# A change to a kernel

A Trainium2 kernel in raw Bass. Each change is traced through the code before it is run; then its result is given, and at the end why.

## The inputs

The reference program's inputs, by name, type and shape:

~~~text
x: float32 [8, 512, 256]
cond_8: float32 [8, 8]
L0_cond_skill_gate: float32 [8, 256, 1024]
L0_cond_skill_up: float32 [8, 256, 1024]
L0_cond_skill_down: float32 [8, 1024, 256]
L0_cond_shared_gate: float32 [256, 1024]
L0_cond_shared_up: float32 [256, 1024]
L0_cond_shared_down: float32 [1024, 256]
L1_cond_W_base: float32 [256, 256]
L1_cond_b_base: float32 [256]
L1_cond_As: float32 [8, 16, 256]
L1_cond_Bs: float32 [8, 256, 16]
~~~

## The kernel

This version passes the check below. Parts that the changes do not touch are left out, as marked.

~~~python
from contextlib import ExitStack
import concourse.bass as bass
from concourse import mybir
ALU = mybir.AluOpType
ACT = mybir.ActivationFunctionType
AX_X = mybir.AxisListType.X
F32 = mybir.dt.float32
F32R = mybir.dt.float32r
U32 = mybir.dt.uint32
P = 128
TOP_K = 2
MOE_SCALE = 1.0 / 12
LORA_SCALE = 32.0 / 16
GATE, UP = 0, 1
S2, S3, S4, S1, A11, A22, A12 = range(7)
B11, B21, B22, T1, T2, T3, T4 = range(7)
A21, B12 = S1, T1
BLOCKS_A = [[A11, A12], [A21, A22]]
BLOCKS_B = [[B11, B12], [B21, B22]]
PRODUCTS = [(0, A11, B11, True), (2, S1, T1, True), (3, S3, T3, True), (1, S2, T2, True),
            (0, A12, B21, False), (2, S4, B22, False), (3, A22, T4, False)]
NP = len(PRODUCTS)
BANKS = [0, 2, 3, 1]
def cond_resid_kernel(nc, x, cond, skill_gate, skill_up, skill_down, shared_gate, shared_up,
                      shared_down, w_base, b_base, lora_a, lora_b, out):
    B, S, H = x.shape
    E, _, I = skill_gate.shape
    R = lora_a.shape[1]
    HC = H // P
    IC = I // P
    PAIRS = IC // 2
    PW = 2 * P
    TT = S // P
    K = TOP_K * IC
    Q = B // 2
    NU = Q * PAIRS
    assert HC == 2 and TT == 4 and E * R == P and H == 256 and S == 512 and E == 8
    assert PAIRS == 4 and Q == 4
    L1_STEP = 6
    CONST_STEP = 3
    BW_STEP = 5
    COEF_STEP = 13
    FOLD_STEP = 12
    W_EFF_STEP = 13
    W_EFF_LO_STEP = 14
    X_STEP = 12
    X_FIRST_STEP = 6
    X1_LO_STEP = 4
    TURN_STEP = 7
    SEVEN = [1, 2, 4, 5, 7]
    FIRST_SEVEN = SEVEN[2:]
    WHOLE_FIRST = len(SEVEN) - len(FIRST_SEVEN)
    NS = len(SEVEN)
    HS = S // 2
    with ExitStack() as ctx:
        def sb(name, shape, dt=F32):
            return ctx.enter_context(nc.sbuf_tensor(name, shape, dt))
        def psum(name):
            return ctx.enter_context(nc.psum_tensor(name, [P, 512], F32))
        def sem(name):
            return ctx.enter_context(nc.semaphore(name))
# ... lines 62 to 96 left out
        xt_dram = nc.dram_tensor("xt_scratch", [B, P, HC * S], F32, kind="Internal").ap()
        sh_dram = nc.dram_tensor("sh_scratch", [B, P, HC * S], F32, kind="Internal").ap()
        rights_dram = nc.dram_tensor("rights_scratch", [B - 1, P, 2 * NP * HS], F32, kind="Internal").ap()
        LO = 2 * NP * P
        def left(j, hl, part, n):
            at = hl * LO + (part * NP + n) * P
            return wide[:, j, at:at + P]
        def lefts(j, hl, parts, n0, n1):
            v = wide[:, j, hl * LO:(hl + 1) * LO].rearrange("p (g n c) -> p g n c", g=2, n=NP)
            return v[:, parts, n0:n1, :]
        def left_c(hl, part, c):
            at = hl * LO + (part * NP + S1 + 2 * c) * P
            return wide[:, 0, at:at + 2 * P]
        def shared_down_of(hl, j, p, m):
            at = ((hl * PAIRS + j) * 2 + p) * H + m * P
            return sh_dn[:, at:at + P]
        def shared_down_pair(hl, j):
            at = (hl * PAIRS + j) * 2 * H
            return sh_dn[:, at:at + 2 * H]
        def right(q, hl, n):
            at = (hl * NP + n) * S
            return xc[q % 2][:, at:at + S]
        def xt(r, c):
            at = (r * HC + c) * S
            return xbuf[:, at:at + S]
        def xh(c, h):
            return xbuf[:, 0:4 * S].rearrange("p (r c h t) -> p r c h t", r=2, c=HC, h=2)[:, :, c, h, :]
        def both(v):
            return v.rearrange("p (r t) -> p r t", r=2)
# ... lines 126 to 135 left out
        def raw_gu(slot):
            return raw[slot][:, 0:4 * PW]
        def raw_dn(slot):
            return raw[slot][:, 4 * PW:6 * PW]
        def raw4(j):
            return raw[j % 2][:, 0:4 * PW].rearrange("p (g n c) -> p g n c", g=2, n=4)
        def raw_part(slot, part):
            return raw[slot][:, part * 2 * PW:(part + 1) * 2 * PW].rearrange("p (c i) -> p c i", c=HC)
        EX = 6 * PW
        GROUP = 3 * PW
        def groups(v):
            return v.rearrange("p (g n) -> p g n", g=2)
        def routed_part(slot, part):
            return groups(raw[slot])[:, part, 0:2 * PW].rearrange("p (c i) -> p c i", c=HC)
        def ex_all(hl, j):
            return wide[:, j, hl * EX:(hl + 1) * EX]
        def gu_of(v):
            return groups(v)[:, :, 0:2 * PW]
        def dn_of(v):
            return groups(v)[:, :, 2 * PW:GROUP]
        def but_a21(v):
            return groups(v)[:, :, P:GROUP]
        def ex_gu(hl, j, part, c, p):
            at = hl * EX + part * GROUP + c * PW + p * P
            return wide[:, j, at:at + P]
        def ex_dn(hl, j, p, m):
            at = hl * EX + p * GROUP + 2 * PW + m * P
            return wide[:, j, at:at + P]
        def sums_x(par, hl):
            if par == 0:
                return xc[0][:, 4096 + hl * 1024:4096 + (hl + 1) * 1024]
            return sh_dn[:, 2048 + hl * 1024:2048 + (hl + 1) * 1024]
        def sums_x_all(par):
            return xc[0][:, 4096:6144] if par == 0 else sh_dn[:, 2048:4096]
        def sums_w(par, n_s, hl):
            at = 2048 + (par + n_s) % 2 * 2048 + hl * 1024
            return xc[1][:, at:at + 1024].rearrange("p (g n c) -> p g n c", g=2, n=4)
        def ex_left(par, n_s, hl, part, n):
            if n in (S1, S2, S3, S4):
                return sums_w(par, n_s, hl)[:, part, n, :]
            c, p = {A11: (0, 1), A12: (1, 1), A22: (1, 0)}[n]
            return ex_gu(hl, SEVEN[n_s] % PAIRS, part, c, p)
        def ex_right(par, hl, n):
            if n in (T1, T2, T3, T4):
                return sums_x(par, hl)[:, (n - T1) * HS:(n - T1 + 1) * HS]
            at = {B11: 0, B21: S, B22: S + HS}[n]
            return x_cur(par, hl)[:, at:at + HS]
        def x_cur(par, hl):
            return xc[0][:, par * 2048 + hl * 1024:par * 2048 + (hl + 1) * 1024]
# ... lines 185 to 260 left out
        sh_inner_ready = sem("sh_inner_ready")
        acc1_out = sem("acc1_out")
        routed = sem("routed")
        experts_known = sem("experts_known")
# ... lines 265 to 311 left out
        FIRST = [0, 2, 1, 3]
        FIRST_DONE = [[0, 4, 1, 5], [2, 6, 3, 7]]
        def nth(u, t):
            return 4 * u + (FIRST[t] if u == 0 else t) + 1
        def blocks(u, part, t):
            return (FIRST_DONE[part][t] if u == 0 else 8 * u + 4 * part + t) + 1
        def matrix_no(u, part):
            return 2 * (u - PAIRS) + part
        def products(u, part, n):
            return 8 * PAIRS + NP * matrix_no(u, part) + n + 1
        def rights(q, n):
            return 4 if q == 0 else 4 + NP * (q - 1) + n
        LEFT_BLOCKS = [3, 4, 6, 8]
        LEFT_SUMS = [5, 7, 9, 10]
        LAST_PARTS = [(c, slice(h * S // 2, (h + 1) * S // 2)) for c in range(2) for h in range(2)]
        SPLIT_FIRST = {0: 2, 2: 3, 5: 4, 7: 5, 8: 6, 10: 7, 12: 8, 14: 9}
        SPLIT_LATER = {0: 2, 6: 4, 7: 5, 8: 6, 10: 7, 12: 8, 14: 9}
        SUMS_FIRST = {4: 2, 7: 3, 10: 4, 13: 5}
        SUMS_LATER = {0: 1, 4: 2, 10: 4, 13: 5}
        def sevens_of(first):
            return FIRST_SEVEN if first else SEVEN
        def seventh(b, k, first):
            return sum(2 * pr < k for pr in sevens_of(first)) + (0 if first else b * NS - WHOLE_FIRST)
        def whole(b, k, first):
            now = k - 2 * sum(2 * pr < k for pr in sevens_of(first))
            return now if first else b * (K - 2 * NS) + 2 * WHOLE_FIRST + now
        def seven_no(b, n_s):
            return b * NS + n_s - WHOLE_FIRST
        block = ctx.enter_context(nc.Block())
        @block.sync
        def _(sp):
# ... lines 343 to 345 left out
            def load_gate_up(j):
                cols = slice(j * PW, (j + 1) * PW)
                sp.dma_start(raw_part(j % 2, GATE), sg[:, :, cols]).then_inc(sh_landed[j], 16)
                sp.dma_start(raw_part(j % 2, UP), su[:, :, cols]).then_inc(sh_landed[j], 16)
            def load_down(j):
                sp.dma_start(raw_dn(j % 2).rearrange("p (c h) -> p c h", c=2), sd[j]).then_inc(dn_landed[j], 16)
# ... lines 352 to 362 left out
            def fill_slot(j, gate, up, down):
                cols = slice(j * PW, (j + 1) * PW)
                sp.dma_start(routed_part(j, GATE), gate[:, :, cols]).then_inc(raw_landed[j], 16)
                sp.dma_start(routed_part(j, UP), up[:, :, cols]).then_inc(raw_landed[j], 16)
                sp.dma_start(dn_of(raw[j]), down[j]).then_inc(raw_landed[j], 16)
            def load_x_blocks(b, blk):
                rows = x[b].rearrange("(a r t) h -> r t a h", r=32, t=TT)
                for c in range(HC):
                    for g in range(4):
                        h0 = c * P + 32 * g
                        sp.dma_start(blk[32 * g:32 * (g + 1), c, :].rearrange("r (t a h) -> r t a h", t=TT, h=32),
                                     rows[:, :, :, h0:h0 + 32]).then_inc(x_landed[b % 2], 16)
            def store_xt(qn, r):
                if qn == 0:
                    sp.wait_ge(xt0_in, 2 * r + 2)
                else:
                    sp.wait_ge(xt_in, 4 * (qn - 1) + 2 * r + 2)
                sp.dma_start(xt_dram[2 * qn + r], xbuf[:, r * 2 * S:(r + 1) * 2 * S]).then_inc(xt_stored[r], 16)
            def shared_place(q, n):
                if q == 0:
                    return sh_dram[n], stage[:, n, :]
                return (sh_dram[2 * q:2 * q + 2].rearrange("r p (m h t) -> p m h r t", m=HC, h=2)[:, :, n],
                        stage[:, n, :].rearrange("p (m r t) -> p m r t", m=HC, r=2))
            def store_shared(q):
                sp.wait_ge(acc0_out, 2 * (q + 1))
                to, what = shared_place(q, 0)
                sp.dma_start(to, what).then_inc(sh_stored, 16)
                sp.wait_ge(acc1_out, 2 * (q + 1))
                to, what = shared_place(q, 1)
                sp.dma_start(to, what).then_inc(sh_stored, 16)
            def store_rights(q):
                sp.wait_ge(right_ready, rights(q, NP))
                sp.wait_ge(right_hi, rights(q, NP))
                v = xc[q % 2].bitcast(F32).rearrange("p (n r t) -> p n r t", r=2, t=HS)
                for r in range(2):
                    sp.dma_start(rights_dram[2 * q - 1 + r].rearrange("p (n t) -> p n t", t=HS), v[:, :, r, :])\
                        .then_inc(rights_stored, 16)
# ... lines 400 to 439 left out
            def first_expert():
                e = sp.value_load(top_e[0:1, 0, 0:1], min_val=0, max_val=E - 1)
                return (sk_gate[bass.ds(e, 1)].rearrange("e p c i -> (e p) c i"),
                        sk_up[bass.ds(e, 1)].rearrange("e p c i -> (e p) c i"),
                        sk_down[bass.ds(e, 1)].rearrange("e j p c h -> (e j) p c h"))
# ... lines 445 to 537 left out
            def tokens(b):
                sp.wait_ge(base_ready, b + 1)
                sp.wait_ge(x_ready, b + 1)
                sp.dma_start(xf, xt_dram[b + 1]).then_inc(xf_landed, 16)
# ... lines 542 to 552 left out
        def _(pool):
            G = nc.gpsimd
# ... lines 555 to 641 left out
            def row_sum(b):
                pool.wait_ge(xf_landed, b * 16 + 16)
                pool.wait_ge(base_landed, b * 16 + 16)
                for n in range(4):
                    part = slice(n * HS, (n + 1) * HS)
                    done = G.tensor_tensor(base[:, part], base[:, part], xf[:, part], ALU.add)
                done.then_inc(base_ready, 1)
# ... lines 649 to 665 left out
        def _(pe):
            PASSES = [(0, 0), (0, 1), (1, 0)]
            def product(dst, left_, right_, start, stop, adds=False):
                for n, (a, b) in enumerate(PASSES):
                    last = pe.matmul(dst, left_[a], right_[b], start=start and n == 0,
                                     stop=stop and n == len(PASSES) - 1, skip_group_check=adds)
                return last
            def output(j, part, t, bank):
                for c in range(HC):
                    last = product(ring[bank][:], [left(j, hl, part, BLOCKS_A[t // 2][c]) for hl in range(2)],
                                   [right(0, hl, BLOCKS_B[c][t % 2]) for hl in range(2)], c == 0, c == HC - 1)
                last.then_inc(product_done, 1)
# ... lines 678 to 752 left out
            def shared_down_part(u, p):
# ... lines 754 to 758 left out
                if q > 0 and j == 0 and p == 0:
                    pe.wait_ge(acc0_out, 2 * q)
                    pe.wait_ge(acc1_out, 2 * q)
                for b in range(2):
                    pe.wait_ge(sh_inner_ready, 4 * u + 2 * p + b + 1)
# ... lines 764 to 768 left out
            def turn(dst, src, c):
                for t in range(TT):
                    last = pe.transpose(dst[:, t * P:(t + 1) * P], src[:, t, c * P:(c + 1) * P], ident[:])
                last.then_inc(turned, 1)
# ... lines 773 to 824 left out
            def down_chunk(k, first):
                return 1 - k % 2 if k // 2 in sevens_of(first) else k % 2
            def down(b, k, first):
                j, p = k % IC // 2, down_chunk(k, first)
                pe.wait_ge(inner_ready, b * K + k + 1)
                for m in range(HC):
                    last = product(ps_acc[m][:], [ex_dn(hl, j, p, m) for hl in range(2)],
                                   [v[:, k % 4, :] for v in inner_s], k == 0, k == K - 1)
                    if k == K - 1 and m < HC - 1:
                        last.then_inc(sum_done, 1)
                last.then_inc(down_done, 1)
            def fold(b):
                pe.wait_ge(bw_ready, b + 1)
                for c in range(HC):
                    last = product(ps_misc[0][:, c * H:(c + 1) * H],
                                   [v[:, c * P:(c + 1) * P] for v in a_s], [v for v in bw_s], True, True)
                last.then_inc(fold_done, 1)
            def layer1(b):
                pe.wait_ge(x1_ready, b + 1)
                pe.wait_ge(w_eff_ready, b + 1)
                for m in range(HC):
                    for c in range(HC):
                        last = product(ps_misc[m][:], [w[:, c * H + m * P:c * H + (m + 1) * P] for w in w_eff_s],
                                       [v[:, c, :] for v in x1_s], c == 0, c == HC - 1)
                    last.then_inc(l1_done, 1)
            def down_last():
                b = B - 1
                def one(m, k, hl_w, hl_x):
                    return pe.matmul(ps_acc[m][:], ex_dn(hl_w, k % IC // 2, down_chunk(k, False), m), inner_s[hl_x][:, k % 4, :],
                                     start=False, stop=k == K - 1 and (hl_w, hl_x) == (0, 1))
                for m in range(HC):
                    for k in (K - 2, K - 1):
                        pe.wait_ge(inner_hi, b * K + k + 1)
                        one(m, k, 0, 0)
                        one(m, k, 1, 0)
                        pe.wait_ge(inner_ready, b * K + k + 1)
                        last = one(m, k, 0, 1)
                        if m > 0:
                            last.then_inc(down_done, 1)
                    if m == 0:
                        last.then_inc(sum_done, 1)
            def layer1_last():
                b = B - 1
                def one(t, c, hl_x, hl_w, start, stop):
                    return pe.matmul(last_bank[t][:, 0:H], x1_s[hl_x][:, c, t * P:(t + 1) * P],
                                     w_eff_s[hl_w][:, c * H:(c + 1) * H], start=start, stop=stop)
                pe.wait_ge(w_eff_ready, b + 1)
                for half in range(2):
                    pe.wait_ge(x1_hi, b * 2 + half + 1)
                    for hl_w in range(2):
                        for t in range(2 * half, 2 * half + 2):
                            one(t, 0, 0, hl_w, hl_w == 0, False)
                for half in range(2):
                    pe.wait_ge(x1_ready, b + half + 1)
                    for t in range(2 * half, 2 * half + 2):
                        one(t, 0, 1, 0, False, False)
                for half in range(2):
                    pe.wait_ge(x1_hi, b * 2 + 3 + half)
                    for hl_w in range(2):
                        for t in range(2 * half, 2 * half + 2):
                            one(t, 1, 0, hl_w, False, False)
                    pe.wait_ge(x1_ready, b + 3 + half)
                    for t in range(2 * half, 2 * half + 2):
                        one(t, 1, 1, 0, False, True).then_inc(l1_done, 1)
            def turn_constants():
                pe.wait_ge(layer1_landed, 6 * 16)
                for c in range(HC):
                    for o in range(HC):
                        pe.transpose(ps_misc[0][:, c * H + o * P:c * H + (o + 1) * P],
                                     w_nat[:, o, c * P:(c + 1) * P], ident[:])
                for o in range(HC):
                    last = pe.transpose(ps_misc[1][:, o * P:(o + 1) * P], b_nat[:, o, :], ident[:])
                last.then_inc(turned_w, 1)
            def row(b, par, first, steps=range(K)):
                for k in steps:
                    if k == 0:
                        pe.wait_ge(x_ready, b + 1)
                        if not first:
                            pe.wait_ge(rights_landed, b * 48 - 32)
                    if k % 2 == 0:
                        pe.wait_ge(weights_ready, b * (TOP_K * PAIRS) + k // 2 + 1)
                    if k // 2 in sevens_of(first):
                        if k % 2 == 0:
                            seven_products(b, par, k, SEVEN.index(k // 2), first)
                            if k == 2:
                                pe.wait_ge(x1_done, b * 2)
                            down(b, k - 2, first)
                            down(b, k - 1, first)
                        continue
                    behind_seven = k // 2 - 1 in sevens_of(first) or (k < 2 and not first)
                    st = seventh(b, k, first)
                    if behind_seven:
                        if k % 2 == 0:
                            pe.wait_ge(ex_mul, 3 * st - 2)
                    elif k >= 2:
                        pe.wait_ge(gelu_done, whole(b, k - 1, first))
                    elif k == 0:
                        pe.wait_ge(sh_mul, 4 * (NU - 1) + 1)
                    else:
                        pe.wait_ge(u1_done, 2 * (NU - PAIRS))
                    project(par, k, ring[k % 2], GATE).then_inc(gate_done, 1)
                    if behind_seven:
                        pe.wait_ge(ex_c_done, 2 * st - 1 + k % 2)
                    elif k >= 2:
                        pe.wait_ge(mul_done, whole(b, k - 1, first))
                    else:
                        pe.wait_ge(c_done, 4 * (NU - PAIRS) - 1 + k)
                    project(par, k, ring[2 + k % 2], UP).then_inc(up_done, 1)
                    if k == 1 and first:
                        shared_down_part(NU - 1, 0)
                        shared_down_part(NU - 1, 1)
                    if k == 1 and not first:
                        down(b - 1, K - 2, False)
                        down(b - 1, K - 1, False)
                    if k == 2:
                        pe.wait_ge(acc0_out, 2 * Q)
                    if k >= 2 and k // 2 - 1 not in sevens_of(first):
                        down(b, k - 2, first)
                    elif k > 2 and k % 2 == 1:
                        down(b, k - 3, first)
                        down(b, k - 2, first)
                    if k == L1_STEP + 1 and not first:
                        layer1(b - 1)
                    if k == CONST_STEP and first:
                        pe.wait_ge(acc1_out, 2 * Q)
                        turn_constants()
                    if k == FOLD_STEP:
                        if first:
                            pe.wait_ge(w_turned, 1)
                        else:
                            pe.wait_ge(o_ready, b * 2)
                        fold(b)
            row(0, 0, True)
            row(1, 1, False, range(TURN_STEP))
            with pe.Fori(0, (B - 2) // 2) as i:
                row(i * 2 + 1, 1, False, range(TURN_STEP, K))
                row(i * 2 + 2, 0, False)
                row(i * 2 + 3, 1, False, range(TURN_STEP))
            row(B - 1, 1, False, range(TURN_STEP, K))
            down_last()
            layer1_last()
        @block.scalar
        def _(act):
            def take_hi(dst, src):
                return nc.scalar.copy(dst, src)
            def gelu_of(dst, src):
                return nc.scalar.activation(dst, src, ACT.Gelu_apprx_tanh)
            def split_left(j):
                act.wait_ge(sh_landed[j], 32)
                take_hi(lefts(j, 0, slice(0, 2), S1, A12 + 1), raw4(j)).then_inc(left_hi, 1)
            def split_sums(j):
                act.wait_ge(s_made, j + 1)
                act.wait_ge(product_done, 8 * (j + 1))
                take_hi(lefts(j, 0, slice(0, 2), S2, S1 + 1), s_tmp).then_inc(left_hi, 1)
            def split_shared_down(j):
                act.wait_ge(dn_landed[j], 16)
                take_hi(shared_down_pair(0, j), raw_dn(j % 2)).then_inc(sh_dn_hi, 1)
            def take_xt(idx, bank):
                act.wait_ge(turned, idx + 1)
                act.wait_ge(right_ready, idx + 1)
                nc.scalar.copy(xt(idx // 2, idx % 2), bank[:]).then_inc(xt0_in, 1)
            def split_right(qn, n, src):
                if qn > 0 and n == B11:
                    if qn > 1:
                        act.wait_ge(product_done, products(PAIRS * (qn - 1) - 1, UP, NP - 1)
                                    if qn > 2 else 8 * PAIRS)
                    if qn == Q - 1:
                        act.wait_ge(rights_stored, 32)
                if qn > 0 and n in (B11, B21, B22):
                    act.wait_ge(xt_in, 4 * (qn - 1) + (3 if n == B11 else 4))
                    take_hi(both(right(qn, 0, n)), src).then_inc(right_hi, 1)
                else:
                    take_hi(right(qn, 0, n), src).then_inc(right_hi, 1)
            def split_routed_gu(b, s, j, freed, count):
                act.wait_ge(raw_landed[j], b * (48 * TOP_K) + 48 * (s + 1))
                act.wait_ge(freed, count)
                return take_hi(gu_of(ex_all(0, j)), gu_of(raw[j]))
            def split_routed_dn(j):
                take_hi(dn_of(ex_all(0, j)), dn_of(raw[j])).then_inc(weights_hi, 1)
            def split_routed(b, s, j, seven, freed, count):
                act.wait_ge(raw_landed[j], b * (48 * TOP_K) + 48 * (s + 1))
                act.wait_ge(freed, count)
                if seven:
                    take_hi(but_a21(ex_all(0, j)), but_a21(raw[j])).then_inc(weights_hi, 1)
                else:
                    take_hi(ex_all(0, j), raw[j]).then_inc(weights_hi, 1)
            def split_sums_x(to, b):
                act.wait_ge(ex_t_made, b + 1)
                take_hi(to[0], t_tmp).then_inc(ex_t_hi, 1)
            act.wait_ge(ident_ready, 1)
            gelu_of(table[:], ident[:, 0:1])
            def inner_part(u, t):
                act.wait_ge(sh_mul, nth(u, t))
                if u > 0 and t % 2 == 0:
                    act.wait_ge(sh_down_done, 2 * (u - 1) + t // 2 + 1)
                take_hi(inner_s[0][:, t, :], i_t[t]).then_inc(sh_inner_hi, 1)
            def gelu_block(u, t, bank):
                act.wait_ge(product_done, blocks(u, GATE, t))
                if u > 0:
                    act.wait_ge(sh_mul, nth(u - 1, t))
                gelu_of(g_t[t], ring[bank][:]).then_inc(sh_gelu, 1)
            def copy_out(u, part):
                m = matrix_no(u, part)
                for n, to, bank in ((0, u1, 0), (1, v57, 2)):
                    act.wait_ge(product_done, products(u, part, n))
                    if n == 0 and m > 0:
                        act.wait_ge(c_done, 2 * m)
                        act.wait_ge(c22_done, m)
                    nc.scalar.copy(to, ring[bank][:]).then_inc(copied, 1)
            def gelu_sums(u):
                m = matrix_no(u, GATE)
                act.wait_ge(product_done, products(u, GATE, 4))
                act.wait_ge(sh_mul, 4 * (u - 1) + 1)
                gelu_of(g_t[0], ring[0][:]).then_inc(sh_gelu, 1)
                for t in range(1, 4):
                    if t < 3:
                        act.wait_ge(c_done, 2 * m + t)
                    else:
                        act.wait_ge(c22_done, m + 1)
                    gelu_of(g_t[t], g_t[t]).then_inc(sh_gelu, 1)
            def acc0_to_stage(q):
                act.wait_ge(sh_down_done, 2 * PAIRS * (q + 1))
                if q < Q - 1:
                    act.wait_ge(right_ready, rights(q + 1, NP))
                else:
                    act.wait_ge(sh_stored, 32 * q)
                for m in range(HC):
                    nc.scalar.copy(stage[:, 0, m * S:(m + 1) * S], acc[0][m][:]).then_inc(acc0_out, 1)
            v0 = raw[0][:, 0:4 * PW].rearrange("p (g c i) -> p g c i", g=2, c=HC)
            act.wait_ge(gate0_landed[0], 16)
            take_hi(left_c(0, 0, 0), v0[:, 0, 0, :]).then_inc(left_hi, 1)
# ... lines 1056 to 1078 left out
            inner_part(0, 1)
            split_sums(0)
            for u in range(1, NU):
                q, j = divmod(u, PAIRS)
# ... lines 1083 to 1129 left out
                if q == 0:
                    split_sums(u)
                if u in (NU - PAIRS, NU - 3):
                    jr = u - (NU - PAIRS)
# ... lines 1134 to 1140 left out
            def add_bias(b):
                for m in range(HC):
                    act.wait_ge(l1_done, b * 2 + m + 1)
                    nc.scalar.activation(o_t[:, m, :], ps_misc[m][:], ACT.Identity, bias=bias_t[:, m:m + 1])\
                        .then_inc(o_t_done, 1)
            def layer1_hi(b):
                for c in range(HC):
                    act.wait_ge(x1_done, b * 2 + c + 1)
                    take_hi(x1_s[0][:, c, :], x1[:, c * S:(c + 1) * S]).then_inc(x1_hi, 1)
            def split_sums_w(b, par, n_s, b_first):
                st = seven_no(b, n_s)
                act.wait_ge(ex_s_made, st + 1)
                if not b_first or SEVEN[n_s] > FIRST_SEVEN[1]:
                    act.wait_ge(ex_product, (st - 1) * NP)
                take_hi(sums_w(par, n_s, 0), s_tmp).then_inc(ex_s_hi, 1)
            def ex_copy_out(b, n_s, first):
                st = seven_no(b, n_s)
                if first and SEVEN[n_s] == FIRST_SEVEN[0]:
                    act.wait_ge(turned_w, 1)
                    act.wait_ge(a_ready, 1)
                elif SEVEN[n_s] == L1_STEP // 2 + 1:
                    act.wait_ge(o_ready, b * 2)
                for n, to, bank in ((0, ex_u1, 0), (1, ex_v, 2)):
                    act.wait_ge(ex_product, st * NP + n + 1)
                    if n == 0:
                        act.wait_ge(ex_mul, 3 * st)
                    nc.scalar.copy(to, ring[bank][:]).then_inc(ex_copied, 1)
            def ex_gelu_of(b, k, n_s, first):
                st = seven_no(b, n_s)
                act.wait_ge(ex_product, st * NP + 5)
                act.wait_ge(mul_done, whole(b, k, first))
                gelu_of(gelu[0][:, 0:HS], ring[0][:, 0:HS]).then_inc(ex_gelu, 1)
                act.wait_ge(ex_c_done, 2 * st + 1)
                act.wait_ge(ex_c22_done, st + 1)
                gelu_of(gelu_by[:, :, HS:S], ex_c2[:, :, 0:HS]).then_inc(ex_gelu, 1)
                act.wait_ge(ex_c_done, 2 * st + 2)
                gelu_of(gelu[1][:, 0:HS], ex_c21[:, 0:HS]).then_inc(ex_gelu, 1)
            def ex_inner_hi(b, k, n_s):
                st = seven_no(b, n_s)
                for i in range(2):
                    act.wait_ge(ex_mul, 3 * st + 2 + i)
                    act.wait_ge(down_done, b * K + k + i - 3)
                    take_hi(inner_s[0][:, k % 4 + i, :], inner[i]).then_inc(inner_hi, 1)
            def row(b, par, first, last):
                split_at = SPLIT_FIRST if first else SPLIT_LATER
                sums_at = SUMS_FIRST if first else SUMS_LATER
                def split_pair(pr):
                    seven = pr % (2 * PAIRS) in sevens_of(first and pr < 2 * PAIRS)
                    if pr >= 2 * PAIRS:
                        if not last:
                            split_routed(b + 1, 0, pr - 2 * PAIRS, seven, down_done, b * K + 2 * pr - 6)
                    elif pr >= PAIRS:
                        split_routed(b, 1, pr - PAIRS, seven, down_done, b * K + 2 * pr - 6)
                    elif first:
                        split_routed(b, 0, pr, seven, product_done, products(NU - PAIRS + pr, UP, NP - 1))
                    else:
                        split_routed(b, 0, pr, seven, down_done, b * K + 2 * pr - 6)
                def split_sums(n_s):
                    if n_s < NS:
                        split_sums_w(b, par, n_s, first)
                    elif not last:
                        split_sums_w(b + 1, 1 - par, n_s - NS, False)
                def fold_hi():
                    act.wait_ge(w_eff_done, b + 1)
                    take_hi(w_eff_s[0], w_eff[:]).then_inc(w_eff_hi, 1)
                for k in range(K):
                    if k // 2 in sevens_of(first):
                        if k % 2 == 0:
                            n_s = SEVEN.index(k // 2)
                            ex_copy_out(b, n_s, first)
                            if k == 2:
                                act.wait_ge(down_done, b * K)
                                split_routed_dn(3)
                                layer1_hi(b - 1)
                            if k in sums_at:
                                split_sums(sums_at[k])
                            if k in split_at:
                                split_pair(split_at[k])
                            if k == W_EFF_LO_STEP:
                                fold_hi()
                            ex_gelu_of(b, k, n_s, first)
                            ex_inner_hi(b, k, n_s)
                        continue
                    act.wait_ge(gate_done, whole(b, k, first) + 1)
                    if k < 2 and first:
                        act.wait_ge(sh_mul, 4 * (NU - 1) + k + 1)
                    elif k // 2 - 1 in sevens_of(first) or k < 2:
                        act.wait_ge(ex_mul, 3 * seventh(b, k, first))
                    else:
                        act.wait_ge(mul_done, whole(b, k - 1, first))
                    gelu_of(gelu[k % 2], ring[k % 2][:]).then_inc(gelu_done, 1)
                    if k in sums_at:
                        split_sums(sums_at[k])
                    if k in split_at:
                        split_pair(split_at[k])
                    if k == 1 and not first:
                        split_routed_gu(b, 0, 3, ex_product, (b * NS - WHOLE_FIRST) * NP).then_inc(gu_hi, 1)
                    if k == (BW_STEP if first else 0):
                        act.wait_ge(b_t_done, 1)
                        act.wait_ge(coef_ready, b + 1)
                        if not first:
                            act.wait_ge(fold_done, b)
                        nc.scalar.activation(bw_s[0], b_t[:], ACT.Identity, scale=coef_now[:, par, TOP_K:TOP_K + 1])\
                            .then_inc(bw_hi, 1)
                    act.wait_ge(mul_done, whole(b, k, first) + 1)
                    if k >= 4 or not first:
                        act.wait_ge(down_done, b * K + k - 3)
                    else:
                        act.wait_ge(sh_down_done, 2 * NU - 1 + k // 2)
                    take_hi(inner_s[0][:, k % 4, :], inner[k % 2]).then_inc(inner_hi, 1)
                    if k == L1_STEP and not first:
                        add_bias(b - 1)
                        split_sums(3)
                    if first and k == 1:
                        acc0_to_stage(Q - 1)
                    if first and k == CONST_STEP:
                        act.wait_ge(layer1_landed, 6 * 16)
                        act.wait_ge(product_done, products(NU - 1, UP, NP - 1))
                        act.wait_ge(rights_stored, 32 * (Q - 1))
                        take_hi(a_s[0], a_nat).then_inc(a_hi, 1)
                    if k == (X_FIRST_STEP if first else X_STEP) and not last:
                        act.wait_ge(xf_landed, b * 16 + 32)
                        if first:
                            act.wait_ge(sums_stored, 16)
                            take_hi(x_cur(1, 0), xf).then_inc(x_hi, 1)
                        else:
                            act.wait_ge(ex_product, (b * NS - WHOLE_FIRST) * NP)
                            take_hi(x_cur(1 - par, 0)[:, HS:S], xf[:, HS:S]).then_inc(x_hi, 1)
            row(0, 0, True, False)
            with act.Fori(0, (B - 2) // 2) as i:
                row(i * 2 + 1, 1, False, False)
                row(i * 2 + 2, 0, False, False)
            row(B - 1, 1, False, True)
            for n, (c, cols) in enumerate(LAST_PARTS):
                act.wait_ge(x1_done, (B - 1) * 2 + n + 1)
                take_hi(x1_s[0][:, c, cols], x1[:, c * S:(c + 1) * S][:, cols]).then_inc(x1_hi, 1)
        @block.vector
        def _(dve):
            V = nc.vector
            def take_lo(dst, src, hi):
                return V.tensor_tensor(dst, src, hi.bitcast(F32), ALU.subtract)
            def split_left(j):
                dve.wait_ge(left_hi, LEFT_BLOCKS[j])
                take_lo(lefts(j, 1, slice(0, 2), S1, A12 + 1), raw4(j), lefts(j, 0, slice(0, 2), S1, A12 + 1))\
                    .then_inc(left_ready, 1)
            def split_sums(j):
                dve.wait_ge(left_hi, LEFT_SUMS[j])
                take_lo(lefts(j, 1, slice(0, 2), S2, S1 + 1), s_tmp, lefts(j, 0, slice(0, 2), S2, S1 + 1))\
                    .then_inc(left_ready, 1)
            def split_shared_down(j):
                dve.wait_ge(sh_dn_hi, j + 1)
                take_lo(shared_down_pair(1, j), raw_dn(j % 2), shared_down_pair(0, j)).then_inc(sh_dn_ready, 1)
            def split_right(qn, n, src, done):
                dve.wait_ge(right_hi, done)
                if qn > 0 and n in (B11, B21, B22):
                    take_lo(both(right(qn, 1, n)), src, both(right(qn, 0, n))).then_inc(right_ready, 1)
                else:
                    take_lo(right(qn, 1, n), src, right(qn, 0, n)).then_inc(right_ready, 1)
            def turn_x(qn, r):
                dve.wait_ge(x_landed[r], 16 + 128 * qn)
                if qn > 1:
                    dve.wait_ge(right_hi, rights(qn - 1, NP))
                    dve.wait_ge(right_ready, rights(qn - 1, NP))
                dve.wait_ge(xt_stored[r], 16 * qn)
                blk = x_blk1 if qn == 1 and r == 1 else x_blk
                for c in range(HC):
                    V.transpose(xt(r, c), blk[:, c, :]).then_inc(xt_in, 1)
            def split_sums_x(to, b):
                dve.wait_ge(ex_t_hi, b + 1)
                take_lo(to[1], t_tmp, to[0]).then_inc(ex_t_ready, 1)
            def split_routed(b, s, j, seven):
                dve.wait_ge(weights_hi, b * (TOP_K * PAIRS) + PAIRS * s + j + 1)
                if seven:
                    take_lo(but_a21(ex_all(1, j)), but_a21(raw[j]), but_a21(ex_all(0, j))).then_inc(weights_ready, 1)
                else:
                    take_lo(ex_all(1, j), raw[j], ex_all(0, j)).then_inc(weights_ready, 1)
            def mul_block(u, t, bank):
                dve.wait_ge(sh_gelu, nth(u, t))
                dve.wait_ge(product_done, blocks(u, UP, t))
                if u > 0:
                    dve.wait_ge(sh_inner_hi, 4 * (u - 1) + t + 1)
                V.tensor_tensor(i_t[t], g_t[t], ring[bank][:], ALU.mult).then_inc(sh_mul, 1)
            def sums(u, part):
                m = matrix_no(u, part)
                dve.wait_ge(product_done, products(u, part, 2))
                dve.wait_ge(copied, 2 * m + 2)
                V.tensor_tensor(v57, ring[3][:], v57, ALU.add).then_inc(v_done, 1)
                dve.wait_ge(product_done, products(u, part, 3))
                V.tensor_tensor(u1, ring[1][:], u1, ALU.add).then_inc(u1_done, 1)
            def off_diagonals(u, part):
                m = matrix_no(u, part)
                dve.wait_ge(u1_done, m + 1)
                for n in range(2):
                    to = (g_t if part == GATE else i_t)[1 + n]
                    dve.wait_ge(product_done, products(u, part, 5 + n))
                    if part == UP:
                        dve.wait_ge(sh_inner_hi, 4 * (u - 1) + 2 + n)
                    V.tensor_tensor(to, ring[2 + n][:], u1, ALU.add).then_inc(c_done, 1)
            def shared_mul(u, t):
                dve.wait_ge(sh_gelu, 4 * u + t + 1)
                m = matrix_no(u, UP)
                if t == 0:
                    dve.wait_ge(product_done, products(u, UP, 4))
                    dve.wait_ge(sh_inner_hi, 4 * (u - 1) + 1)
                    V.tensor_tensor(i_t[0], g_t[0], ring[0][:], ALU.mult).then_inc(sh_mul, 1)
                else:
                    if t < 3:
                        dve.wait_ge(c_done, 2 * m + t)
                    else:
                        dve.wait_ge(c22_done, m + 1)
                    V.tensor_tensor(i_t[t], g_t[t], i_t[t], ALU.mult).then_inc(sh_mul, 1)
            def inner_part(u, t):
                dve.wait_ge(sh_inner_hi, 4 * u + t + 1)
                take_lo(inner_s[1][:, t, :], i_t[t], inner_s[0][:, t, :]).then_inc(sh_inner_ready, 1)
            def acc1_to_stage(q):
                dve.wait_ge(sh_down_done, 2 * PAIRS * (q + 1))
                if q == 0:
                    dve.wait_ge(left_hi, LEFT_SUMS[PAIRS - 1])
                else:
                    dve.wait_ge(sh_stored, 32 * q)
                for m in range(HC):
                    V.tensor_copy(stage[:, 1, m * S:(m + 1) * S], acc[1][m][:]).then_inc(acc1_out, 1)
            def route_scores():
                dve.wait_ge(cond_landed, 16)
# ... lines 1365 to 1370 left out
            def route_experts():
                dve.wait_ge(routed, 1)
                for b in range(B):
                    last = V.max_index(top_e[:, b], top[:, b], logits[:, b])
                last.then_inc(experts_known, 1)
# ... lines 1376 to 1417 left out
            inner_part(0, 1)
            split_sums(0)
            for u in range(1, NU):
                q, j = divmod(u, PAIRS)
# ... lines 1422 to 1443 left out
                if u == PAIRS:
                    split_sums(PAIRS - 1)
                if more and j == 2:
                    split_right(qn, B21, xh(1, 0), rights(qn, 2))
# ... lines 1448 to 1469 left out
                else:
# ... lines 1471 to 1476 left out
                    if u < PAIRS - 1:
                        split_sums(u)
                if more and j == 1:
                    split_right(qn, B11, xh(0, 0), rights(qn, 1))
# ... lines 1481 to 1486 left out
            def layer1_constants():
                dve.wait_ge(a_hi, 1)
                take_lo(a_s[1], a_nat, a_s[0]).then_inc(a_ready, 1)
                dve.wait_ge(turned_w, 1)
                V.tensor_copy(b_t[:], ps_misc[1][:, 0:H]).then_inc(b_t_done, 1)
                V.tensor_copy(w_id[:], ps_misc[0][:]).then_inc(w_turned, 1)
                dve.wait_ge(w_turned, 1)
                for c in range(HC):
                    d = w_id[:, c * H + c * P:c * H + (c + 1) * P]
                    V.tensor_tensor(d, d, ident[:], ALU.add).then_inc(w_id_done, 1)
# ... lines 1497 to 1505 left out
            def layer1_lo(b):
                dve.wait_ge(x1_hi, b * 2 + 2)
                take_lo(x1_s[1], x1.rearrange("p (c s) -> p c s", c=HC), x1_s[0]).then_inc(x1_ready, 1)
            def fold_lo(b):
                dve.wait_ge(w_eff_hi, b + 1)
                take_lo(w_eff_s[1], w_eff[:], w_eff_s[0]).then_inc(w_eff_ready, 1)
            def turn_output(b):
                dve.wait_ge(out_landed, b * 128)
                dve.wait_ge(o_t_done, b * 2 + 2)
                V.transpose(stage[:, 0, :], post[:, 0:2 * S]).then_inc(o_ready, 2)
            def split_sums_w(b, par, n_s):
                dve.wait_ge(ex_s_hi, seven_no(b, n_s) + 1)
                take_lo(sums_w(par, n_s, 1), s_tmp, sums_w(par, n_s, 0)).then_inc(ex_s_split, 1)
            def ex_inner(par, s, to, g, up):
                V.scalar_tensor_tensor(out=to, in0=g, scalar=coef_now[:, par, s:s + 1], in1=up,
                                       op0=ALU.mult, op1=ALU.mult).then_inc(ex_mul, 1)
# ... lines 1522 to 1530 left out
            def ex_seven(b, par, k, n_s, behind_seven):
                st = seven_no(b, n_s)
                s = k // IC
                dve.wait_ge(ex_product, st * NP + 3)
                dve.wait_ge(ex_copied, 2 * st + 2)
                V.tensor_tensor(ex_v, ring[3][:], ex_v, ALU.add).then_inc(ex_v_done, 1)
                if behind_seven:
                    seven_rest(b, k - 2, False)
                dve.wait_ge(ex_product, st * NP + 4)
                V.tensor_tensor(ex_u1, ring[1][:], ex_u1, ALU.add).then_inc(ex_u1_done, 1)
                dve.wait_ge(ex_v_done, st + 1)
                dve.wait_ge(ex_u1_done, st + 1)
                V.tensor_tensor(ex_c22, ex_v, ex_u1, ALU.add).then_inc(ex_c22_done, 1)
                dve.wait_ge(ex_gelu, 3 * st + 1)
                dve.wait_ge(inner_ready, b * K + k)
                ex_inner(par, s, inner[0][:, 0:HS], gelu[0][:, 0:HS], ring[0][:, HS:S])
                dve.wait_ge(ex_product, st * NP + 6)
                V.tensor_tensor(ex_c12, ring[2][:], ex_u1, ALU.add).then_inc(ex_c_done, 1)
                dve.wait_ge(ex_product, st * NP + 7)
                V.tensor_tensor(ex_c21, ring[3][:], ex_u1, ALU.add).then_inc(ex_c_done, 1)
                dve.wait_ge(ex_gelu, 3 * st + 2)
                dve.wait_ge(ex_c22_done, st + 1)
                dve.wait_ge(ex_c_done, 2 * st + 1)
                ex_inner(par, s, inner_by[:, :, HS:S], gelu_by[:, :, HS:S], ex_c2[:, :, HS:S])
                dve.wait_ge(ex_gelu, 3 * st + 3)
                dve.wait_ge(ex_c_done, 2 * st + 2)
                ex_inner(par, s, inner[1][:, 0:HS], gelu[1][:, 0:HS], ex_c21[:, HS:S])
            def row(b, par, first, last):
                split_at = SPLIT_FIRST if first else SPLIT_LATER
                sums_at = SUMS_FIRST if first else SUMS_LATER
                def split_pair(pr):
                    if pr < 2 * PAIRS:
                        split_routed(b, pr // PAIRS, pr % PAIRS, pr in sevens_of(first))
                    elif not last:
                        split_routed(b + 1, 0, pr - 2 * PAIRS, pr - 2 * PAIRS in SEVEN)
                def split_sums(n_s):
                    if n_s < NS:
                        split_sums_w(b, par, n_s)
                    elif not last:
                        split_sums_w(b + 1, 1 - par, n_s - NS)
                def fold_sum():
                    dve.wait_ge(fold_done, b + 1)
                    dve.wait_ge(w_id_done, HC)
                    V.tensor_tensor(w_eff[:], ps_misc[0][:], w_id[:], ALU.add).then_inc(w_eff_done, 1)
                def rest_of_x():
                    dve.wait_ge(x_hi, b + 2)
                    cols = slice(0, 2 * S) if first else slice(HS, S)
                    take_lo(x_cur(1 - par, 1)[:, cols], xf[:, cols], x_cur(1 - par, 0)[:, cols]).then_inc(x_ready, 1)
                for k in range(K):
                    s = k // IC
                    if k // 2 in sevens_of(first):
                        if k % 2 == 0:
                            ex_seven(b, par, k, SEVEN.index(k // 2), k // 2 - 1 in sevens_of(first))
                            if k == 2:
                                dve.wait_ge(weights_hi, b * (TOP_K * PAIRS) + 4)
                                take_lo(dn_of(ex_all(1, 3)), dn_of(raw[3]), dn_of(ex_all(0, 3))).then_inc(weights_ready, 1)
                            if k == X1_LO_STEP and not first:
                                fold_lo(b - 1)
                            elif k in sums_at:
                                split_sums(sums_at[k])
                            elif k in split_at:
                                split_pair(split_at[k])
                            if k // 2 + 1 not in sevens_of(first):
                                seven_rest(b, k, last and k + 2 == K)
                            if k == X1_LO_STEP and not first:
                                layer1_lo(b - 1)
                                split_sums(sums_at[k])
                            elif k in sums_at and k in split_at:
                                split_pair(split_at[k])
                            if k == W_EFF_LO_STEP and last:
                                fold_lo(b)
                        continue
                    dve.wait_ge(gelu_done, whole(b, k, first) + 1)
                    dve.wait_ge(up_done, whole(b, k, first) + 1)
                    if k % 2 == 0 and (k // 2 - 1 in sevens_of(first) or (k == 0 and not first)):
                        dve.wait_ge(inner_ready, b * K + k)
                    if k == 0:
                        if first:
                            dve.wait_ge(coef_done, 2)
                            V.tensor_copy(coef_now[:, 0, :], coef[:, 0, :]).then_inc(coef_ready, 1)
                        dve.wait_ge(coef_ready, b + 1)
                    if first and k < 2:
                        dve.wait_ge(sh_inner_hi, 4 * (NU - 1) + k + 1)
                    V.scalar_tensor_tensor(out=inner[k % 2], in0=gelu[k % 2], scalar=coef_now[:, par, s:s + 1],
                                           in1=ring[2 + k % 2][:], op0=ALU.mult, op1=ALU.mult)\
                        .then_inc(mul_done, 1)
                    if k == 1 and not first:
                        dve.wait_ge(gu_hi, b)
                        take_lo(gu_of(ex_all(1, 3)), gu_of(raw[3]), gu_of(ex_all(0, 3)))
                        layer1_sum(b - 1)
                    if k in sums_at:
                        split_sums(sums_at[k])
                    if k in split_at:
                        split_pair(split_at[k])
                    if k == (BW_STEP if first else 0):
                        dve.wait_ge(bw_hi, b + 1)
                        V.scalar_tensor_tensor(out=bw_s[1], in0=b_t[:], scalar=coef_now[:, par, TOP_K:TOP_K + 1],
                                               in1=bw_s[0].bitcast(F32), op0=ALU.mult, op1=ALU.subtract)\
                            .then_inc(bw_ready, 1)
                    dve.wait_ge(inner_hi, b * K + k + 1)
                    take_lo(inner_s[1][:, k % 4, :], inner[k % 2], inner_s[0][:, k % 4, :])\
                        .then_inc(inner_ready, 1)
                    if first and k == 1:
                        acc1_to_stage(Q - 1)
                    if k == L1_STEP and not first:
                        turn_output(b - 1)
                        split_sums(3)
                    if k == CONST_STEP and first:
                        layer1_constants()
                    if k == (X_FIRST_STEP if first else X_STEP) and not last:
                        rest_of_x()
                    if k == W_EFF_STEP:
                        fold_sum()
                    if k == COEF_STEP and not last:
                        V.tensor_copy(coef_now[:, 1 - par, :], coef[:, b + 1, :]).then_inc(coef_ready, 1)
            def last_lo(n):
                c, cols = LAST_PARTS[n]
                dve.wait_ge(x1_hi, (B - 1) * 2 + n + 1)
                take_lo(x1_s[1][:, c, cols], x1[:, c * S:(c + 1) * S][:, cols], x1_s[0][:, c, cols])\
                    .then_inc(x1_ready, 1)
            row(0, 0, True, False)
            with dve.Fori(0, (B - 2) // 2) as i:
                row(i * 2 + 1, 1, False, False)
                row(i * 2 + 2, 0, False, False)
            row(B - 1, 1, False, True)
            dve.wait_ge(base_ready, B)
            for c in range(HC):
                if c == 0:
                    dve.wait_ge(sum_done, B)
                else:
                    dve.wait_ge(down_done, B * K)
                for half in range(2):
                    cols = LAST_PARTS[2 * c + half][1]
                    V.tensor_tensor(x1[:, c * S:(c + 1) * S][:, cols], ps_acc[c][:, cols],
                                    base[:, c * S:(c + 1) * S][:, cols], ALU.add).then_inc(x1_done, 1)
                if c == 0:
                    last_lo(0)
                    last_lo(1)
            last_lo(2)
            last_lo(3)
            dve.wait_ge(out_landed, (B - 1) * 128)
            for t in range(TT):
                dve.wait_ge(l1_done, (B - 1) * 2 + t + 1)
                V.tensor_tensor(o_row[:, t, :], last_bank[t][:, 0:H], bias[:], ALU.add).then_inc(o_ready, 1)
_INS = ["x", "cond_8", "L0_cond_skill_gate", "L0_cond_skill_up", "L0_cond_skill_down", "L0_cond_shared_gate",
        "L0_cond_shared_up", "L0_cond_shared_down", "L1_cond_W_base", "L1_cond_b_base", "L1_cond_As",
        "L1_cond_Bs"]
def kernel(**inputs):
    import numpy as _np
    import concourse.bacc as _bacc
    from concourse import mybir as _mybir
    from concourse.bass_utils import run_bass_kernel_spmd as _run
    nc = _bacc.Bacc("TRN2", target_bir_lowering=False, num_devices=1)
    arrays, args = {}, []
    for name in _INS:
        a = _np.ascontiguousarray(inputs[name])
        arrays[f"in_{name}_dram"] = a
        args.append(nc.dram_tensor(f"in_{name}_dram", a.shape, _mybir.dt.from_np(a.dtype), kind="ExternalInput").ap())
    shape = inputs["x"].shape
    args.append(nc.dram_tensor("out_0_dram", shape, _mybir.dt.float32, kind="ExternalOutput").ap())
    cond_resid_kernel(nc, *args)
    r = _run(nc, [arrays], core_ids=[0])
    return r.results[0]["out_0_dram"]
~~~

## The check

Each version is built for the chip and then run in the instruction-level simulator with its race detector on. The run must end, and the outputs must be finite and agree with the reference within bounds. A version can fail by a data race, a semaphore race, a deadlock, NaN or inf, wrong values, a read of memory that it has not written, or a refusal by the build. The simulator fills memory that was never written with NaN and refuses most reads of bytes that still belong to an earlier tile.

## Change 1, to the kernel above

~~~diff
--- before.py
+++ after.py
@@ -938,16 +938,13 @@
                         down(b - 1, K - 1, False)
                     if k == 2:
                         pe.wait_ge(acc0_out, 2 * Q)
+                    if k == L1_STEP + 1 and not first:
+                        layer1(b - 1)
                     if k >= 2 and k // 2 - 1 not in sevens_of(first):
                         down(b, k - 2, first)
                     elif k > 2 and k % 2 == 1:
                         down(b, k - 3, first)
                         down(b, k - 2, first)
-                    if k == L1_STEP + 1 and not first:
-                        layer1(b - 1)
-                    if k == CONST_STEP and first:
-                        pe.wait_ge(acc1_out, 2 * Q)
-                        turn_constants()
                     if k == FOLD_STEP:
                         if first:
                             pe.wait_ge(w_turned, 1)
@@ -1249,8 +1246,9 @@
                         act.wait_ge(sh_down_done, 2 * NU - 1 + k // 2)
                     take_hi(inner_s[0][:, k % 4, :], inner[k % 2]).then_inc(inner_hi, 1)
                     if k == L1_STEP and not first:
+                        split_sums(3)
+                    if k == L1_STEP + 1 and not first:
                         add_bias(b - 1)
-                        split_sums(3)
                     if first and k == 1:
                         acc0_to_stage(Q - 1)
                     if first and k == CONST_STEP:
@@ -1633,8 +1631,9 @@
                     if first and k == 1:
                         acc1_to_stage(Q - 1)
                     if k == L1_STEP and not first:
+                        split_sums(3)
+                    if k == L1_STEP + 1 and not first:
                         turn_output(b - 1)
-                        split_sums(3)
                     if k == CONST_STEP and first:
                         layer1_constants()
                     if k == (X_FIRST_STEP if first else X_STEP) and not last:
~~~

### Trace

1. Hunks in order.
   - PE `row`: `layer1(b - 1)` at k == 7 of later rows moves ahead of `down(b, k - 3)` and `down(b, k - 2)`. It touches `ps_misc`, `x1_ready`, `w_eff_ready` and `l1_done`.
   - Same hunk: the block `if k == CONST_STEP and first:` goes, with `pe.wait_ge(acc1_out, 2 * Q)` and `turn_constants()`. It touches `ps_misc[0]`, `ps_misc[1]`, `layer1_landed` and `turned_w`.
   - ScalarE `row`: `split_sums(3)` stays at k == 6, and `add_bias(b - 1)` moves to k == 7.
   - VectorE `row`: `split_sums(3)` stays at k == 6, and `turn_output(b - 1)` moves to k == 7.

2. Moved `layer1`. For b = 1, k = 7, k // 2 = 3 is not in `SEVEN` = [1, 2, 4, 5, 7], so the ordinary branch runs. Can its waits be met there? `x1_ready` comes from `layer1_lo(b - 1)` on VectorE at k == 4, and `w_eff_ready` from `fold_lo(b - 1)` at k == 4. Neither needs `down` of chunks 4 or 5, which were formerly issued ahead of it. `layer1` sits after `project(... UP)` for k = 7, so `up_done` for that step is already queued. No cycle arises here.

3. Moved `add_bias`. At k = 7 ScalarE has passed `gate_done`, `gelu_of`, `mul_done` and `take_hi`, then waits for `l1_done` at b * 2 + m + 1 with the argument b - 1. PE issues `layer1` at k = 7 behind the UP projection, whose inputs do not need `add_bias`. The next step, k = 8, has pair 4 = `L1_STEP // 2 + 1`, where `ex_copy_out` waits `o_ready` >= 2b. VectorE supplies that at its k = 7 through `turn_output`, after `o_t_done`. The order is reachable. The buffer behind `o_t`/`post` is declared in left-out lines, so its overlap with others is not judged.

4. Moved `split_sums(3)`. It waits `ex_s_made` on ScalarE, then `ex_s_hi` on VectorE; the GpSimd side is left out. It now runs without `l1_done` or `o_t_done` ahead of it at k = 6, and its own counters still tie the writer of `s_tmp` to both readers.

5. Removed block. Who else raises `turned_w`? The printed increment is `last.then_inc(turned_w, 1)` at the end of `turn_constants`. The only printed call was the removed one, and the diff adds no call. The waits on it remain:
   - VectorE `layer1_constants`: `dve.wait_ge(turned_w, 1)`.
   - ScalarE `ex_copy_out` at row 0, k = 8: `act.wait_ge(turned_w, 1)`.
   
   PE's `fold(0)` also follows `pe.wait_ge(w_turned, 1)`, and `w_turned` is raised by VectorE after its `turned_w` wait.

6. Row 0 by hand. `FIRST_SEVEN` = [4, 5, 7], so k = 0..7 are whole steps. On VectorE at k = 3, the multiply brings `mul_done` to 4 and `take_lo` brings `inner_ready` to 4. `layer1_constants()` then waits `a_hi` >= 1, which ScalarE gives at its k = 3, and performs `take_lo` into `a_s[1]`. It next waits `turned_w` >= 1 with the value at 0, and VectorE stops.

7. Can the others run on? ScalarE at k = 4 waits `mul_done` >= 4, does the gelu (`gelu_done` = 5), then waits `mul_done` >= `whole(0, 4, True) + 1` = 5, which only VectorE raises. It stops. PE at k = 5 needs `mul_done` >= 4 and passes, and `down(0, 3)` needs `inner_ready` >= 4 and passes. At k = 6 it projects GATE under `gelu_done` >= 5, then waits `mul_done` >= 5 before UP. It stops. All three engines stand in row 0.

8. Could a race surface before that stop? The lost `acc1_out` wait protected `acc1_to_stage` reads against the constants' transposes into `ps_misc`, but those transposes are gone too. The printed later `ps_misc` writers are `fold(0)` at k = 12 and `layer1` in row 1, and PE reaches neither. `down` at k = 2 keeps `acc0_out` >= 2Q. The bank mapping of `ps_acc` is left out, but its guards are unchanged. `layer1`, `add_bias` and `turn_output` at their new positions belong to rows after 0, so they are never reached.

9. Weighing. The reordering in later rows closes on its counters as far as printed. The missing `turn_constants()` is certain on every schedule: `turned_w` has waiters and no printed producer, and it is met at row 0, k = 3 on VectorE, ahead of any output from row 0. The forecast is a hang. The remaining doubt is a second call in left-out lines, for which nothing printed speaks.

Verdict before the run: it deadlocks (chance of passing: 2 in 100).

### Result

The version deadlocked.

~~~text
DeadlockException: Deadlock detected!
simulate(): machine quiescent with 48 timeline(s) still parked — deadlock:
  core 0 I-1244: parked on SemWait { wait: SyncWait { sync_type: semaphore, id: 196, ant_name: Some("ex_s_split"), wait_mode: sem_ge_imm, wait_value: Some(1), wait_reg: None }, receive_overhead_ns: 35 }
  core 0 I-2970: parked on SemWait { wait: SyncWait { sync_type: semaphore, id: 170, ant_name: Some("mul_done"), wait_mode: sem_ge_imm, wait_value: Some(5), wait_reg: None }, receive_overhead_ns: 29 }
[cut]
~~~

## Trying a fix

Steps 5 to 7 found this. In the cut message, `mul_done` 5 is their k = 4 product; `ex_s_split` 1 would come from the VectorE `split_sums` at k = 4, also unreached. PE must supply `turned_w` again, behind `acc1_out`, at its old row 0 step.

~~~diff
--- before.py
+++ after.py
@@ -946,4 +946,7 @@
                         down(b, k - 3, first)
                         down(b, k - 2, first)
+                    if k == CONST_STEP and first:
+                        pe.wait_ge(acc1_out, 2 * Q)
+                        turn_constants()
                     if k == FOLD_STEP:
                         if first:
~~~

PE raises `turned_w` at k = 3 of row 0 again, so VectorE leaves `layer1_constants` and `mul_done` reaches 5. The earlier `layer1` and the later `add_bias` and `turn_output` stay, and now run for the first time. Their printed counters close: `ex_copy_out` and `fold` still wait for `o_ready`. The risk is a left-out wait on `o_ready` ahead of the load that `split_pair(5)` needs at k = 7, or an overlap with `o_t`. That is the smaller likelihood. Chance of passing: 83 in 100.

The patched version passed the check.

The run confirms that restoring the block ends the deadlock with the moved `layer1`, `add_bias` and `turn_output` kept. It was not run on a chip. The patch cures the fault and gives up only the removal of the block. The forecast's left-out wait and overlap with `o_t` were guesses, and neither failed the check. The restored `acc1_out` wait was not tested alone. By the printed lines, the block could also stand ahead of `down(b, k - 2, first)` at k = 3. That place was not run, and the loads behind `layer1_landed` and the mapping of the PSUM banks are in left-out lines.

## Why change 1 failed

The deciding rule comes from the code: a wait for a value that its semaphore has not reached needs an increment that some engine still issues. Before the change, `last.then_inc(turned_w, 1)` on the last transpose of `turn_constants()` met it, and the same call made the data that VectorE copies to `b_t` and `w_id`. A chip would be harmed too, since the Trainium skill's page on debugging hangs lists unsatisfiable semaphore waits as a cause of hangs (not run).

The trace in hindsight. Steps 5 and 6 decided it, and they hold.

Step 7 is false where it says ScalarE at k = 4 "waits `mul_done` >= 4, does the gelu". The line uses `whole(b, k - 1, first)`, which is 3; the later wait for 5 is right. Step 7 also passes over ScalarE's `split_sums(2)` at k = 4, which comes before the wait for 5 and needs `ex_s_made` from a part left out.

Step 4's claim about the counters of `s_tmp` and step 8's reason for the `acc1_out` wait rest on left-out lines. The patched version keeps the three moves and passes, so the doubts of steps 2 to 4 are settled for the check. That the one restored call ends the deadlock also settles step 9's doubt of a second call in left-out lines.

To carry over. When a call is moved and a neighbouring block disappears in the same edit, list each semaphore that the lost block raised and look for a remaining increment behind every wait on it.
